# A change to a kernel

A Trainium2 kernel in Tile for eight cores. Each change is traced through the code before it is run; then its result is given, and at the end why.

## The inputs

From the reference program:

~~~python
kernel_name = 'mk_seq_preln_d1_jaxref_r4_cf9b87'
~~~

The reference program's inputs, by name, type and shape, before any split over the cores:

~~~text
L0_attn_input_tensor: bfloat16 [4, 1024, 256]
L0_attn_ln_gamma: bfloat16 [256]
L0_attn_ln_beta: bfloat16 [256]
L0_attn_W_in: bfloat16 [256, 1160]
L0_attn_b_in: bfloat16 [1160]
L0_attn_A_log: bfloat16 [8]
L0_attn_D_skip: bfloat16 [8]
L0_attn_dt_bias: bfloat16 [8]
L0_attn_W_out: bfloat16 [512, 256]
L0_attn_b_out: bfloat16 [256]
L0_ffn_Wr: bfloat16 [8, 256]
L0_ffn_br: bfloat16 [8]
L0_ffn_Wl1: bfloat16 [8, 256, 1024]
L0_ffn_bl1: bfloat16 [8, 1024]
L0_ffn_Wl2: bfloat16 [8, 512, 256]
L0_ffn_bl2: bfloat16 [8, 256]
L0_ffn_biases_N: bfloat16 [8]
~~~

## The kernel

This version passes the check below. Parts that the changes do not touch are left out, as marked.

~~~python
import concourse.bass as bass
from concourse import mybir
F32 = mybir.dt.float32
BF = mybir.dt.bfloat16
ACT = mybir.ActivationFunctionType
OP = mybir.AluOpType
EPS = 1e-5
NT = 4
ORDERED = {mybir.EngineType.PE, mybir.EngineType.Activation, mybir.EngineType.DVE, mybir.EngineType.Pool}
def input_shard_spec():
    return {"L0_attn_input_tensor": (("core_a", "core_b"), "hbm", None)}
def kernel(tc, ins, outs):
    nc = tc.nc
    V, S, G, PE = nc.vector, nc.scalar, nc.gpsimd, nc.tensor
    out = outs[0]
    x = ins["L0_attn_input_tensor"]
    W_in, W_out = ins["L0_attn_W_in"], ins["L0_attn_W_out"]
    Wl1, Wl2 = ins["L0_ffn_Wl1"], ins["L0_ffn_Wl2"]
    with (
        tc.sbuf_pool(name="const", bufs=1) as cp,
        tc.sbuf_pool(name="work", bufs=2) as wp,
        tc.psum_pool(name="ps", bufs=1) as pp,
    ):
        def ps_t():
            return pp.tile([128, 1024], BF, tag="pt", name="pt", bufs=2)
        def ps_m(shape=(128, 512)):
            return pp.tile(list(shape), F32, tag="mm", name="mm", bufs=6)
        x_sb = cp.tile([128, NT, 256], BF, name="x_sb")
        xv = x[:, :, :].rearrange("b (c p) d -> p (b c) d", p=128)
        nc.sync.dma_start(out=x_sb[:, 0:2, :], in_=xv[:, 0:2, :])
        nc.scalar.dma_start(out=x_sb[:, 2:4, :], in_=xv[:, 2:4, :])
        w_in = cp.tile([128, 2, 1160], BF, name="w_in")
        w_inv = W_in[:, :].rearrange("(k p) n -> p k n", p=128)
        nc.scalar.dma_start(out=w_in[:, :, 512:1160], in_=w_inv[:, :, 512:1160])
        vec = cp.tile([4, 128], BF, name="vec")
        nc.sync.dma_start(out=vec[0:2, :], in_=ins["L0_attn_ln_gamma"][:].rearrange("(k p) -> k p", p=128))
        nc.sync.dma_start(out=vec[2:4, :], in_=ins["L0_attn_ln_beta"][:].rearrange("(k p) -> k p", p=128))
        srow = cp.tile([1, 32], BF, name="srow")
        nc.sync.dma_start(out=srow[:, 0:8], in_=ins["L0_attn_A_log"][:].unsqueeze(0))
        nc.sync.dma_start(out=srow[:, 8:16], in_=ins["L0_attn_D_skip"][:].unsqueeze(0))
        ones = cp.tile([128, 512], BF, name="ones")
        V.memset(ones[:], 1.0)
        o128 = ones[:, 0:128]
        mhalf = cp.tile([128, 4], F32, name="mhalf")
        V.memset(mhalf[:], -0.5)
        one1 = cp.tile([128, 1], F32, name="one1")
        V.memset(one1[:], 0.0)
        brow = cp.tile([128, 1160], BF, name="brow")
        V.memset(brow[:], 0.0)
        nc.sync.dma_start(out=brow[0:1, :], in_=ins["L0_attn_b_in"][:].unsqueeze(0))
        nc.sync.dma_start(out=brow[1:2, 1152:1160], in_=ins["L0_attn_dt_bias"][:].unsqueeze(0))
        w_cc = cp.tile([128, 2, 128], BF, name="w_cc")
        b_cc = cp.tile([128, 128], BF, name="b_cc")
        V.memset(b_cc[:], 0.0)
        for g in range(2):
            nc.sync.dma_start(out=w_cc[:, :, g * 64 : (g + 1) * 64], in_=w_inv[:, :, 1088:1152])
            nc.sync.dma_start(out=b_cc[0:1, g * 64 : (g + 1) * 64], in_=ins["L0_attn_b_in"][1088:1152].unsqueeze(0))
# ... lines 58 to 66 stand in the diff
            nc.sync.dma_start(
                out=wl1[:, 2 * q : 2 * q + 2, :, :],
                in_=Wl1[2 * q : 2 * q + 2, :, :].rearrange("e (k p) n -> p e k n", p=128),
            )
            nc.sync.dma_start(
                out=wl2[:, 2 * q : 2 * q + 2, :, :],
                in_=Wl2[2 * q : 2 * q + 2, :, :].rearrange("e (k p) n -> p e k n", p=128),
            )
        vec2 = cp.tile([64, 128], BF, name="vec2")
        wr = cp.tile([8, 256], BF, name="wr")
        bo = cp.tile([128, 272], BF, name="bo")
        V.memset(bo[:], 0.0)
        nc.sync.dma_start(out=bo[0:1, 0:256], in_=ins["L0_attn_b_out"][:].unsqueeze(0))
        nc.sync.dma_start(out=bo[0:1, 256:264], in_=ins["L0_ffn_br"][:].unsqueeze(0))
        nc.sync.dma_start(out=bo[0:1, 264:272], in_=ins["L0_ffn_br"][:].unsqueeze(0))
        nc.sync.dma_start(out=bo[1:2, 264:272], in_=ins["L0_ffn_biases_N"][:].unsqueeze(0))
        nc.sync.dma_start(out=wr[:], in_=ins["L0_ffn_Wr"][:, :])
        nc.sync.dma_start(out=vec2[:, :], in_=ins["L0_ffn_bl1"][:, :].rearrange("e (m p) -> (e m) p", p=128))
        load_experts(0)
        ident = cp.tile([128, 128], BF, name="ident")
        triU = cp.tile([128, 128], BF, name="triU")
        triS = cp.tile([128, 128], BF, name="triS")
        m1 = cp.tile([128, 128], BF, name="m1")
        triX = cp.tile([128, 128, 8], BF, name="triX")
        iotaX = cp.tile([128, 64, 8], BF, name="iotaX")
        flags = cp.tile([128, 2], F32, name="flags")
        V.memset(flags[:, 0:1], 0.0)
        V.memset(flags[:, 1:2], 1.0)
        st = cp.tile([128, NT, 6], F32, name="st")
        mv = cp.tile([128, NT, 2], F32, name="mv")
        rv = cp.tile([128, NT], F32, name="rv")
        u = cp.tile([128, NT, 256], BF, name="u")
        nT = cp.tile([128, 2, 512], BF, name="nT")
        vcol = cp.tile([128, 4], F32, name="vcol")
        bc = cp.tile([128, 16], F32, name="bc")
        eA = cp.tile([128, 8], F32, name="eA")
        D_bc = cp.tile([128, 8], BF, name="D_bc")
        dmy = cp.tile([128, 1], F32, name="dmy")
        dt = cp.tile([128, NT, 8], F32, name="dt")
        a = cp.tile([128, NT, 8], BF, name="a")
        ecs = cp.tile([128, 152], F32, name="ecs")
        dtw = cp.tile([128, 2, NT, 8], F32, name="dtw")
        xwF = cp.tile([128, NT, 8, 64], BF, name="xwF")
        DI = cp.tile([128, 8, 128], BF, name="DI")
        xs = cp.tile([128, NT, 8, 64], BF, name="xs")
        xw = cp.tile([128, 3, 8, 64], BF, name="xw")
        dtx = cp.tile([128, NT, 8, 64], BF, name="dtx")
        Bt = cp.tile([128, NT, 64], BF, name="Bt")
        BT = cp.tile([64, 512], BF, name="BT")
        CT = cp.tile([128, 512], BF, name="CT")
        dec = cp.tile([128, NT, 4], F32, name="dec")
        pdec = cp.tile([128, NT, 4], F32, name="pdec")
        H = cp.tile([128, 3, 256], F32, name="H")
        hp = cp.tile([128, 256], BF, name="hp")
        hb = cp.tile([128, NT, 256], BF, name="hb")
        Fb = cp.tile([128, 256], BF, name="Fb")
        aU = cp.tile([128, NT, 128, 8], BF, name="aU")
        M = cp.tile([128, NT, 8, 128], BF, name="M")
        sz = cp.tile([128, NT, 512], BF, name="sz")
        r1 = cp.tile([128, NT], F32, name="r1")
        nm1 = cp.tile([128, NT], F32, name="nm1")
        base = cp.tile([128, NT, 256], F32, name="base")
        every = cp.tile([128, 8, 256], BF, name="every")
        vcol2 = cp.tile([128, 64], F32, name="vcol2")
        wrT = cp.tile([128, 2, 16], BF, name="wrT")
        x1 = cp.tile([128, NT, 256], F32, name="x1")
        n2 = cp.tile([128, NT, 256], BF, name="n2")
        x2 = cp.tile([128, NT, 256], BF, name="x2")
        s2 = cp.tile([128, NT, 6], F32, name="s2")
        m2 = cp.tile([128, NT, 2], F32, name="m2")
        def spin(n, w=512):
            pw = ps_m()
            for _ in range(n):
                PE.matmul(pw[:, 0:w], lhsT=o128, rhs=ones[:, 0:w], start=True, stop=True)
        def tok(k, c):
            return nT[:, k, c * 128 : (c + 1) * 128]
        def proj(dst, c, lo, hi):
            PE.matmul(dst, lhsT=tok(0, c), rhs=w_in[:, 0, lo:hi], start=True, stop=False)
            PE.matmul(dst, lhsT=tok(1, c), rhs=w_in[:, 1, lo:hi], start=False, stop=False)
            PE.matmul(dst, lhsT=o128, rhs=brow[:, lo:hi], start=False, stop=True)
        def rows(t):
            return t.rearrange("p h d -> p (h d)")
        with tc.manual_schedule(engines=ORDERED):
# ... lines 150 to 152 left out
            G.iota(iotaX[:], pattern=[[1, 64], [0, 8]], base=-256, channel_multiplier=0,
                   allow_small_or_imprecise_dtypes=True)
            G.affine_select(out=ident[:], in_=o128, compare_op=OP.is_equal, fill=0.0, base=0,
                            pattern=[[-1, 128]], channel_multiplier=1)
            G.affine_select(out=triU[:], in_=o128, compare_op=OP.is_ge, fill=0.0, base=0,
                            pattern=[[1, 128]], channel_multiplier=-1)
            G.affine_select(out=m1[:], in_=o128, compare_op=OP.is_gt, fill=0.0, base=0,
                            pattern=[[-1, 128]], channel_multiplier=1)
            S.activation(out=dmy[:], in_=one1[:], func=ACT.Exp)
            for c in range(NT):
                V.bn_stats(out=st[:, c, :], in_=x_sb[:, c, :])
                if c % 2:
                    V.bn_aggr(out=mv[:, c - 1, :], in_=st[:, c - 1, :])
                    V.bn_aggr(out=mv[:, c, :], in_=st[:, c, :])
                    hs = slice(c - 1, c + 1)
                    V.tensor_scalar(out=rv[:, hs], in0=mv[:, hs, 1], scalar1=1.0 + EPS, scalar2=EPS * EPS,
                                    op0=OP.mult, op1=OP.add)
                    G.tensor_tensor(out=rv[:, hs], in0=rv[:, hs], in1=mhalf[:, 0:2], op=OP.pow)
            spin(6)
            pb = ps_m()
            PE.matmul(pb[:, 0:16], lhsT=ones[0:1, 0:128], rhs=srow[:, 0:16], start=True, stop=True)
            pt = ps_t()
            PE.transpose(pt[:, 0:4], vec[:, :], ident[0:4, 0:4])
            V.tensor_copy(out=vcol[:], in_=pt[:, 0:4])
            V.tensor_copy(out=bc[:], in_=pb[:, 0:16])
            V.tensor_copy(out=D_bc[:], in_=pb[:, 8:16])
            V.tensor_scalar(out=r1[:], in0=mv[:, :, 1], scalar1=EPS, scalar2=None, op0=OP.add)
            S.activation(out=eA[:], in_=bc[:, 0:8], func=ACT.Exp)
            S.activation(out=dmy[:], in_=eA[:, 0:1], func=ACT.Softplus)
            G.tensor_copy(out=triX[:], in_=triU[:].unsqueeze(2).to_broadcast([128, 128, 8]))
            G.tensor_tensor(out=r1[:], in0=r1[:], in1=mhalf[:], op=OP.pow)
            G.tensor_tensor(out=DI[:], in0=ident[:].unsqueeze(1).to_broadcast([128, 8, 128]),
                            in1=D_bc[:].unsqueeze(2).to_broadcast([128, 8, 128]), op=OP.mult)
            G.affine_select(out=triS[:], in_=o128, compare_op=OP.is_gt, fill=0.0, base=0,
                            pattern=[[1, 128]], channel_multiplier=-1)
            for hf in range(2):
                pt = ps_t()
                ptv = pt[:].rearrange("p (k t) -> p k t", k=2)
                for c in (2 * hf, 2 * hf + 1):
                    V.tensor_scalar(out=u[:, c, :], in0=x_sb[:, c, :], scalar1=mv[:, c, 0:1],
                                    scalar2=rv[:, c : c + 1], op0=OP.subtract, op1=OP.mult)
                for c in range(2):
                    for k in range(2):
                        PE.transpose(ptv[:, k, c * 128 : (c + 1) * 128],
                                     u[:, 2 * hf + c, k * 128 : (k + 1) * 128], ident[:])
                V.tensor_scalar(out=nT[:, 0, hf * 256 : (hf + 1) * 256], in0=ptv[:, 0, 0:256],
                                scalar1=vcol[:, 0:1], scalar2=vcol[:, 2:3], op0=OP.mult, op1=OP.add)
                S.activation(out=nT[:, 1, hf * 256 : (hf + 1) * 256], in_=ptv[:, 1, 0:256], func=ACT.Identity,
                             scale=vcol[:, 1:2], bias=vcol[:, 3:4])
                if hf == 0:
                    spin(3)
            px = {}
            def x_proj(c):
                px[c] = ps_m()
                proj(px[c][:], c, 512, 1024)
            pdt = ps_m()
            for c in (0, 1):
                proj(pdt[:, c * 8 : c * 8 + 8], c, 1152, 1160)
            x_proj(0)
            for c in (2, 3):
                proj(pdt[:, c * 8 : c * 8 + 8], c, 1152, 1160)
            S.activation(out=dt[:].rearrange("p c h -> p (c h)"), in_=pdt[:, 0:32], func=ACT.Softplus)
            V.scalar_tensor_tensor(out=a[:], in0=dt[:], scalar=-1.0, in1=eA[:].unsqueeze(1).to_broadcast([128, NT, 8]),
                                   op0=OP.mult, op1=OP.mult)
            x_proj(1)
            pBt = ps_m()
            for c in range(2):
                proj(pBt[:, c * 64 : (c + 1) * 64], c, 1024, 1088)
            pcs = ps_m()
            av = a[:].rearrange("p c h -> p (c h)")
            PE.matmul(pcs[:, 96:128], lhsT=m1[:], rhs=av, start=True, stop=False)
            for d in (1, 2, 3):
                PE.matmul(pcs[:, 96 : 128 - 8 * d], lhsT=o128, rhs=av[:, 8 * d : 32], start=False, stop=(d == 3))
            PE.matmul(pcs[:, 0:32], lhsT=triU[:], rhs=av, start=True, stop=True)
            PE.matmul(pcs[:, 32:64], lhsT=m1[:], rhs=av, start=True, stop=True)
            PE.matmul(pcs[:, 64:96], lhsT=o128, rhs=av, start=True, stop=True)
            for d in (1, 2, 3):
                PE.matmul(pcs[:, 120 + 8 * d : 152], lhsT=o128, rhs=av[:, 0 : 32 - 8 * d], start=(d == 1),
                          stop=(d == 3))
            S.activation(out=ecs[:], in_=pcs[:, 0:152], func=ACT.Exp)
            def ec(b, c):
                return ecs[:, 32 * b + 8 * c : 32 * b + 8 * c + 8]
            def a_tri(q, c):
                q.tensor_tensor(out=aU[:, c], in0=triX[:], in1=a[:, c, :].unsqueeze(1).to_broadcast([128, 128, 8]),
# ... lines 237 to 256 stand in the diff
                    PE.matmul(pF[64 * g : 64 * g + 64, 0:256], lhsT=Bt[:, c, :],
                              rhs=rows(xwF[:, c, 4 * g : 4 * g + 4, :]), start=(c == 0), stop=(c == 3))
            final_state(0)
            final_state(1)
            pB = ps_m()
            for k in range(2):
                PE.matmul(pB[0:64, :], lhsT=w_in[:, k, 1024:1088], rhs=nT[:, k, :], start=(k == 0), stop=False)
            PE.matmul(pB[0:64, :], lhsT=brow[:, 1024:1088], rhs=ones[:], start=False, stop=True)
            final_state(2)
            final_state(3)
            S.copy(out=Fb[:], in_=pF[:, 0:256])
            S.copy(out=BT[:], in_=pB[0:64, :])
# ... lines 269 to 277 stand in the diff
            for k in range(2):
# ... lines 279 to 344 stand in the diff
                                    op=OP.mult)
            def y_in(c):
                py[c] = ps_m()
                for h in range(8):
                    PE.matmul(py[c][:, h * 64 : (h + 1) * 64], lhsT=DI[:, h, :], rhs=xs[:, c, h, :], start=(h == 0),
                              stop=False)
                for h in range(8):
                    PE.matmul(py[c][:, h * 64 : (h + 1) * 64], lhsT=M[:, c, h, :], rhs=dtx[:, c, h, :], start=False,
                              stop=False)
# ... lines 354 to 359 stand in the diff
                for k in range(4):
                    PE.transpose(pt[:, k * 128 : (k + 1) * 128], ygs[c][:, k * 128 : (k + 1) * 128], ident[:])
# ... lines 362 to 379 stand in the diff
                r = R[hf]
                for c in (2 * hf, 2 * hf + 1):
                    V.bn_aggr(out=m2[:, c, :], in_=s2[:, c, :])
                r["rs"] = wp.tile([128, 2], F32, name="rs")
                V.tensor_scalar(out=r["rs"][:], in0=m2[:, 2 * hf : 2 * hf + 2, 1], scalar1=EPS, scalar2=None, op0=OP.add)
                G.tensor_tensor(out=r["rs"][:], in0=r["rs"][:], in1=mhalf[:, 0:2], op=OP.pow)
# ... lines 386 to 401 stand in the diff
                for i in range(2):
                    o = pr[:, i * 16 : i * 16 + 16]
                    PE.matmul(o, lhsT=o128, rhs=bo[:, 256:272], start=True, stop=False)
                    for k in range(2):
                        PE.matmul(o, lhsT=r["n2T"][:, k, i * 128 : (i + 1) * 128], rhs=wrT[:, k, :], start=False,
                                  stop=(k == 1))
                mx = wp.tile([128, 2, 8], F32, name="mx")
                mk = r["mk"] = wp.tile([128, 2, 8], BF, name="mk")
                for i in range(2):
                    V.max(out=mx[:, i, :], in_=pr[:, i * 16 + 8 : i * 16 + 16])
                V.tensor_tensor(out=mk[:], in0=pr[:, 0:32].rearrange("p (i b e) -> p i b e", i=2, b=2)[:, :, 1, :],
                                in1=mx[:, :, 1:2].to_broadcast([128, 2, 8]), op=OP.is_ge)
            def r_slots(hf):
                r = R[hf]
                pk = ps_m()
                PE.matmul(pk[:, 0:16], lhsT=triS[:], rhs=rows(r["mk"][:]), start=True, stop=True)
                pos = wp.tile([128, 2, 8], BF, name="pos")
                V.scalar_tensor_tensor(out=rows(pos[:]), in0=rows(r["mk"][:]), scalar=-256.0, in1=pk[:, 0:16],
                                       op0=OP.mult, op1=OP.add)
                P = r["P"] = wp.tile([128, 2, 64, 8], BF, name="P")
                for i in range(2):
                    V.tensor_tensor(out=P[:, i], in0=iotaX[:],
                                    in1=pos[:, i, :].unsqueeze(1).to_broadcast([128, 64, 8]), op=OP.is_equal)
            def r_gates(hf):
                r = R[hf]
                ms = wp.tile([128, 2, 8], F32, name="ms")
                sS = wp.tile([128, 2], F32, name="sS")
                th = wp.tile([128, 2, 8], F32, name="th")
                for i in range(2):
                    sc = r["pr"][:, i * 16 : i * 16 + 8]
# ... lines 432 to 439 stand in the diff
                for i in range(2):
                    c = 2 * hf + i
                    for k in range(2):
                        pg = ps_m()
                        PE.matmul(pg[:], lhsT=n2[:, c, k * 128 : (k + 1) * 128], rhs=rows(r["P"][:, i]), start=True,
                                  stop=True)
                        src = pg[:].rearrange("p (c e) -> p e c", e=8)
                        if k:
                            S.copy(out=xg[:, :, k, i, :], in_=src)
                        else:
                            V.tensor_copy(out=xg[:, :, k, i, :], in_=src)
            def r_scatter(hf):
                r = R[hf]
                Pw = wp.tile([128, 2, 64, 8], BF, name="Pw")
                PT = r["PT"] = wp.tile([128, 8, 128], BF, name="PT")
                pt = ps_t()
                for i in range(2):
                    V.tensor_tensor(out=Pw[:, i], in0=r["P"][:, i],
                                    in1=r["ew"][:, i, :].unsqueeze(1).to_broadcast([128, 64, 8]), op=OP.mult)
# ... lines 459 to 464 stand in the diff
                pa, pb = ps_m(), ps_m()
                for m in range(4):
                    for k in range(2):
                        PE.matmul(pa[:, m * 128 : (m + 1) * 128], lhsT=wl1[:, e, k, m * 128 : (m + 1) * 128],
                                  rhs=xe[:, k, :], start=(k == 0), stop=(k == 1))
                for m in range(4):
                    for k in range(2):
                        PE.matmul(pb[:, m * 128 : (m + 1) * 128],
                                  lhsT=wl1[:, e, k, 512 + m * 128 : 512 + (m + 1) * 128],
                                  rhs=xe[:, k, :], start=(k == 0), stop=(k == 1))
                hT = hTs[hf, e] = wp.tile([128, 4, 128], BF, name="hT")
                for m in range(4):
                    sa = wp.tile([128, 128], BF, name="sa", bufs=4)
                    j = e * 8 + m
                    S.activation(out=sa[:], in_=pa[:, m * 128 : (m + 1) * 128], func=ACT.Silu,
                                 bias=vcol2[:, j : j + 1])
# ... lines 481 to 498 stand in the diff
                        c = 2 * hf + i
                        V.tensor_tensor(out=x2[:, c, :], in0=acc[hf][i][:, 0:256], in1=x1[:, c, :], op=OP.add)
            ov = out[:, :, :].rearrange("b s d -> (b s) d").rearrange("(r c p) d -> p r c d", r=8, p=128)
            def send(hf):
                ga = cp.tile([128, 8, 512], BF, name=f"ga{hf}")
                with tc.collective(replica_groups=[list(range(8))], shared_outs=[ga[:]], sems=1) as cc:
                    (recv,) = cc.sems
                    inc = cc.remote_dma_broadcast_einops(
                        ga[:], x2[:, 2 * hf : 2 * hf + 2, :].rearrange("p c d -> p (c d)"), remote_sem=recv,
                        repeat="R p f -> S p R f")
                    cc.wait_inc(recv, inc, acquire=[ga[:]])
                gv = ga[:].rearrange("p r (c d) -> p r c d", c=2)
                for i in range(2):
# ... lines 512 to 532 stand in the diff
                PE.transpose(pt[:, 64 + k * 8 : 72 + k * 8], wr[:, k * 128 : (k + 1) * 128], ident[0:8, 0:8])
# ... lines 534 to 571 stand in the diff
                if n < 16:
                    up(*steps[n])
                if n in hooks:
                    hooks[n]()
                if 1 <= n < 17:
                    down(*steps[n - 1])
                if n >= 2:
                    scat(*steps[n - 2])
                if n == 9:
                    send(0)
            send(1)
~~~

## The check

Each version is built for the chip and then run in the instruction-level simulator with its race detector on. The run must end, and the outputs must be finite and agree with the reference within bounds. A version can fail by a data race, a semaphore race, a deadlock, NaN or inf, wrong values, a read of memory that it has not written, or a refusal by the build. The simulator fills memory that was never written with NaN and refuses most reads of bytes that still belong to an earlier tile. Tile gives a tile its slot at its first write; tiles of one tag take their slots in the order in which the code first writes them, while other ready work may be reordered; a deadlock over slots is found when the kernel is built.

## Change 1, to the kernel above

~~~diff
--- before.py
+++ after.py
@@ -58,9 +58,8 @@
         nc.sync.dma_start(out=w_in[:, :, 0:512], in_=w_inv[:, :, 0:512])
         w_out = cp.tile([128, 4, 256], BF, name="w_out")
         nc.sync.dma_start(out=w_out[:], in_=W_out[:, :].rearrange("(k p) n -> p k n", p=128))
-        bl2 = cp.tile([128, 8, 256], BF, name="bl2")
-        nc.sync.dma_start(out=bl2[:].rearrange("p e d -> p (e d)"),
-                          in_=ins["L0_ffn_bl2"][:, :].rearrange("e d -> (e d)").partition_broadcast(128))
+        bl2 = cp.tile([8, 256], BF, name="bl2")
+        nc.sync.dma_start(out=bl2[:], in_=ins["L0_ffn_bl2"][:, :])
         wl1 = cp.tile([128, 8, 2, 1024], BF, name="wl1")
         wl2 = cp.tile([128, 8, 4, 256], BF, name="wl2")
         def load_experts(q):
@@ -237,20 +236,43 @@
                                 op=OP.mult)
             a_tri(V, 0)
             a_tri(G, 3)
+            V.scalar_tensor_tensor(out=nm1[:], in0=mv[:, :, 0], scalar=-1.0, in1=r1[:], op0=OP.mult, op1=OP.mult)
+            V.tensor_scalar(out=r1[:], in0=r1[:], scalar1=1.0, scalar2=None, op0=OP.add)
+            def d_mats(c):
+                Ls[c] = wp.tile([128, 8, 128], BF, name="L", bufs=3)
+                for g in range(2):
+                    pD = ps_m()
+                    PE.matmul(pD[:], lhsT=m1[:], rhs=aU[:, c, 64 * g : 64 * g + 64, :].rearrange("p t h -> p (t h)"),
+                              start=True, stop=True)
+                    S.activation(out=Ls[c][:, :, 64 * g : 64 * g + 64], in_=pD[:].rearrange("p (t h) -> p h t", h=8),
+                                 func=ACT.Exp)
+            Ls = {}
             for b, k in ((0, 3), (1, 1)):
                 V.tensor_tensor(out=rows(dtw[:, b]), in0=rows(dt[:]), in1=ecs[:, 32 * k : 32 * k + 32], op=OP.mult)
             for c in (2, 3):
                 proj(pBt[:, c * 64 : (c + 1) * 64], c, 1024, 1088)
             S.copy(out=rows(Bt[:]), in_=pBt[:, 0:256])
-            for c in range(NT):
-                if c >= 2:
-                    x_proj(c)
+            def xw_final(c):
                 V.tensor_tensor(out=xwF[:, c], in0=px[c][:].rearrange("p (h d) -> p h d", h=8),
                                 in1=dtw[:, 0, c, :].unsqueeze(2).to_broadcast([128, 8, 64]), op=OP.mult)
                 S.copy(out=rows(xs[:, c]), in_=px[c][:])
-                if c < 3:
-                    G.tensor_tensor(out=xw[:, c], in0=xs[:, c],
-                                    in1=dtw[:, 1, c, :].unsqueeze(2).to_broadcast([128, 8, 64]), op=OP.mult)
+            def xw_chunk(c):
+                G.tensor_tensor(out=xw[:, c], in0=xs[:, c],
+                                in1=dtw[:, 1, c, :].unsqueeze(2).to_broadcast([128, 8, 64]), op=OP.mult)
+            def dtx_of(c):
+                G.tensor_tensor(out=dtx[:, c], in0=xs[:, c],
+                                in1=dt[:, c, :].unsqueeze(2).to_broadcast([128, 8, 64]), op=OP.mult)
+            x_proj(2)
+            for c in (1, 2, 3):
+                for g in range(2):
+                    ps = slice(64 * g, 64 * g + 64)
+                    G.tensor_copy(out=pdec[ps, c], in_=ecs[ps, 120 + 8 * c + 4 * g : 124 + 8 * c + 4 * g])
+            d_mats(0)
+            x_proj(3)
+            for c in range(NT):
+                xw_final(c)
+            xw_chunk(0)
+            xw_chunk(1)
             pF = ps_m()
             def final_state(c):
                 for g in range(2):
@@ -269,9 +291,7 @@
             V.tensor_copy(out=dec[0:64], in_=ecs[0:64, 64:96].rearrange("p (c h) -> p c h", h=8)[:, :, 0:4])
             V.tensor_copy(out=dec[64:128], in_=ecs[64:128, 64:96].rearrange("p (c h) -> p c h", h=8)[:, :, 4:8])
             a_tri(V, 1)
-            for e in (2, 4, 6):
-                V.tensor_copy(out=wl1[0:1, e, 0, 0:1], in_=Fb[0:1, 0:1])
-                V.tensor_copy(out=wl2[0:1, e, 0, 0:1], in_=Fb[0:1, 0:1])
+            V.tensor_copy(out=wl1[0:1, 2, 0, 0:1], in_=Fb[0:1, 0:1])
             for q in (1, 2, 3):
                 load_experts(q)
             pC = ps_m()
@@ -279,66 +299,52 @@
                 PE.matmul(pC[:], lhsT=w_cc[:, k, :], rhs=nT[:, k, :], start=(k == 0), stop=False)
             PE.matmul(pC[:], lhsT=b_cc[:], rhs=ones[:], start=False, stop=True)
             S.copy(out=CT[:], in_=pC[:])
-            with tc.collective(replica_groups=[list(range(8))], shared_outs=[every[:]], sems=1) as cc:
-                (recv,) = cc.sems
-                inc = cc.remote_dma_broadcast_einops(every[:], Fb[:], remote_sem=recv, repeat="R p f -> S p R f")
-                for c in range(NT):
-                    G.tensor_tensor(out=dtx[:, c], in0=xs[:, c],
-                                    in1=dt[:, c, :].unsqueeze(2).to_broadcast([128, 8, 64]), op=OP.mult)
-                for c in (1, 2, 3):
-                    for g in range(2):
-                        ps = slice(64 * g, 64 * g + 64)
-                        G.tensor_copy(out=pdec[ps, c], in_=ecs[ps, 120 + 8 * c + 4 * g : 124 + 8 * c + 4 * g])
-                cc.wait_inc(recv, inc, acquire=[every[:]])
             def decay(c):
                 cs = slice(c * 128, (c + 1) * 128)
-                L = wp.tile([128, 8, 128], BF, name="L")
-                for g in range(2):
-                    pD = ps_m()
-                    PE.matmul(pD[:], lhsT=m1[:], rhs=aU[:, c, 64 * g : 64 * g + 64, :].rearrange("p t h -> p (t h)"),
-                              start=True, stop=True)
-                    S.activation(out=L[:, :, 64 * g : 64 * g + 64], in_=pD[:].rearrange("p (t h) -> p h t", h=8),
-                                 func=ACT.Exp)
                 pG = ps_m()
                 PE.matmul(pG[:, 0:128], lhsT=BT[:, cs], rhs=CT[0:64, cs], start=True, stop=True)
                 Gm = wp.tile([128, 128], BF, name="Gm")
                 V.tensor_tensor(out=Gm[:], in0=pG[:, 0:128], in1=triU[:], op=OP.mult)
-                V.tensor_tensor(out=M[:, c, :, :], in0=L[:], in1=Gm[:].unsqueeze(1).to_broadcast([128, 8, 128]),
+                V.tensor_tensor(out=M[:, c, :, :], in0=Ls[c][:], in1=Gm[:].unsqueeze(1).to_broadcast([128, 8, 128]),
                                 op=OP.mult)
             def h4(t):
                 return t.rearrange("p (h d) -> p h d", h=4)
+            pSs = {}
+            def state_mm(c):
+                pSs[c] = ps_m()
+                for g in range(2):
+                    PE.matmul(pSs[c][64 * g : 64 * g + 64, 0:256], lhsT=Bt[:, c, :],
+                              rhs=rows(xw[:, c, 4 * g : 4 * g + 4, :]), start=True, stop=True)
             def state(c):
-                pS = ps_m()
-                for g in range(2):
-                    PE.matmul(pS[64 * g : 64 * g + 64, 0:256], lhsT=Bt[:, c, :],
-                              rhs=rows(xw[:, c, 4 * g : 4 * g + 4, :]), start=True, stop=True)
                 if c == 0:
-                    V.tensor_copy(out=H[:, 0, :], in_=pS[:, 0:256])
+                    V.tensor_copy(out=H[:, 0, :], in_=pSs[c][:, 0:256])
                 else:
                     t = wp.tile([128, 4, 64], F32, name="ht", bufs=5)
                     V.tensor_tensor(out=t[:], in0=h4(H[:, c - 1, :]),
                                     in1=dec[:, c, :].unsqueeze(2).to_broadcast([128, 4, 64]), op=OP.mult)
-                    V.tensor_tensor(out=H[:, c, :], in0=rows(t[:]), in1=pS[:, 0:256], op=OP.add)
+                    V.tensor_tensor(out=H[:, c, :], in0=rows(t[:]), in1=pSs[c][:, 0:256], op=OP.add)
             hts = {}
             def receive():
                 V.tensor_scalar(out=hp[:].unsqueeze(1),
                                 in0=every[:].rearrange("p (b z) f -> p b z f", z=2)[:, bass.ds(slot, 1), 0, :],
                                 scalar1=flags[:, bass.ds(half, 1)], scalar2=None, op0=OP.mult)
-                for c in (1, 2, 3):
-                    hts[c] = wp.tile([128, 4, 64], F32, name="ht", bufs=5)
-                    G.tensor_tensor(out=hts[c][:], in0=h4(hp[:]),
-                                    in1=pdec[:, c, :].unsqueeze(2).to_broadcast([128, 4, 64]), op=OP.mult)
+            def hp_decay(c):
+                hts[c] = wp.tile([128, 4, 64], F32, name="ht", bufs=5)
+                G.tensor_tensor(out=hts[c][:], in0=h4(hp[:]),
+                                in1=pdec[:, c, :].unsqueeze(2).to_broadcast([128, 4, 64]), op=OP.mult)
             def make_hb(c):
                 V.tensor_tensor(out=hb[:, c, :], in0=rows(hts[c][:]), in1=H[:, c - 1, :], op=OP.add)
-            tis, py, ygs, yTs = {}, {}, {}, {}
-            def inter(c):
+            tis, py, ygs, yTs, pIs, pos_ = {}, {}, {}, {}, {}, {}
+            def inter_mm(c):
                 cs = slice(c * 128, (c + 1) * 128)
-                pI = [ps_m(), ps_m()]
-                tis[c] = wp.tile([128, 8, 64], BF, name="ti", bufs=4)
+                pIs[c] = [ps_m(), ps_m()]
                 for g in range(2):
                     ps = slice(64 * g, 64 * g + 64)
                     st_in = hb[ps, c, :] if c else hp[ps, :]
-                    PE.matmul(pI[g][:, 0:256], lhsT=CT[ps, cs], rhs=st_in, start=True, stop=True)
+                    PE.matmul(pIs[c][g][:, 0:256], lhsT=CT[ps, cs], rhs=st_in, start=True, stop=True)
+            def inter(c):
+                pI = pIs[c]
+                tis[c] = wp.tile([128, 8, 64], BF, name="ti", bufs=4)
                 for g in range(2):
                     V.tensor_tensor(out=tis[c][:, 4 * g : 4 * g + 4, :], in0=h4(pI[g][:, 0:256]),
                                     in1=ec(0, c)[:, 4 * g : 4 * g + 4].unsqueeze(2).to_broadcast([128, 4, 64]),
@@ -354,6 +360,7 @@
             def y_out(c):
                 PE.matmul(py[c][:], lhsT=ident[:], rhs=rows(tis[c][:]), start=False, stop=True)
                 ygs[c] = wp.tile([128, 512], BF, name="yg")
+            def y_gate(c):
                 V.tensor_tensor(out=ygs[c][:], in0=py[c][:], in1=sz[:, c, :], op=OP.mult)
             def t_stage(c):
                 pt = ps_t()
@@ -362,18 +369,26 @@
                 yTs[c] = wp.tile([128, 4, 128], BF, name="yT")
                 S.copy(out=yTs[c][:].rearrange("p k t -> p (k t)"), in_=pt[:, 0:512])
             def base_of(c):
-                G.tensor_scalar(out=base[:, c, :], in0=x_sb[:, c, :], scalar1=r1[:, c : c + 1],
-                                scalar2=nm1[:, c : c + 1], op0=OP.mult, op1=OP.add)
+                if c < 2:
+                    S.activation(out=base[:, c, :], in_=x_sb[:, c, :], func=ACT.Identity, scale=r1[:, c : c + 1],
+                                 bias=nm1[:, c : c + 1])
+                else:
+                    G.tensor_scalar(out=base[:, c, :], in0=x_sb[:, c, :], scalar1=r1[:, c : c + 1],
+                                    scalar2=nm1[:, c : c + 1], op0=OP.mult, op1=OP.add)
+            pz = {}
+            def z_proj(c):
+                pz[c] = ps_m()
+                proj(pz[c][:], c, 0, 512)
             def z_gate(c):
-                pz = ps_m()
-                proj(pz[:], c, 0, 512)
-                S.activation(out=sz[:, c, :], in_=pz[:], func=ACT.Silu)
+                S.activation(out=sz[:, c, :], in_=pz[c][:], func=ACT.Silu)
             def o_stage(c):
                 po = ps_m()
                 for k in range(4):
                     PE.matmul(po[:, 0:256], lhsT=yTs[c][:, k, :], rhs=w_out[:, k, :], start=(k == 0), stop=False)
                 PE.matmul(po[:, 0:256], lhsT=o128, rhs=bo[:, 0:256], start=False, stop=True)
-                V.tensor_tensor(out=x1[:, c, :], in0=po[:, 0:256], in1=base[:, c, :], op=OP.add)
+                pos_[c] = po
+            def x_stage(c):
+                V.tensor_tensor(out=x1[:, c, :], in0=pos_[c][:, 0:256], in1=base[:, c, :], op=OP.add)
                 V.bn_stats(out=s2[:, c, :], in_=x1[:, c, :])
             R = {0: {}, 1: {}}
             def r_stats(hf):
@@ -386,16 +401,23 @@
             def r_norm(hf):
                 r = R[hf]
                 n2T = r["n2T"] = wp.tile([128, 2, 256], BF, name="n2T")
-                pt = ps_t()
                 for i in range(2):
                     c = 2 * hf + i
                     V.tensor_scalar(out=n2[:, c, :], in0=x1[:, c, :], scalar1=m2[:, c, 0:1],
                                     scalar2=r["rs"][:, i : i + 1], op0=OP.subtract, op1=OP.mult)
+            def r_trans(hf):
+                r = R[hf]
+                n2T = r["n2T"]
+                for i in range(2):
+                    c = 2 * hf + i
+                    pt = ps_t()
                     for k in range(2):
-                        PE.transpose(pt[:, k * 256 + i * 128 : k * 256 + (i + 1) * 128],
-                                     n2[:, c, k * 128 : (k + 1) * 128], ident[:])
-                V.tensor_copy(out=n2T[:, 0, :], in_=pt[:, 0:256])
-                S.copy(out=n2T[:, 1, :], in_=pt[:, 256:512])
+                        PE.transpose(pt[:, k * 128 : (k + 1) * 128], n2[:, c, k * 128 : (k + 1) * 128], ident[:])
+                    src = pt[:, 0:256].rearrange("p (k t) -> p k t", k=2)
+                    if i:
+                        S.copy(out=n2T[:, :, i * 128 : (i + 1) * 128], in_=src)
+                    else:
+                        V.tensor_copy(out=n2T[:, :, i * 128 : (i + 1) * 128], in_=src)
             def r_top(hf):
                 r = R[hf]
                 pr = r["pr"] = ps_m()
@@ -432,8 +454,10 @@
                     V.scalar_tensor_tensor(out=ms[:, i, :], in0=sc, scalar=-0.5, in1=r["mk"][:, i, :], op0=OP.mult,
                                            op1=OP.mult, accum_out=sS[:, i : i + 1])
                     S.activation(out=th[:, i, :], in_=sc, func=ACT.Tanh, bias=sS[:, i : i + 1])
-                r["ew"] = wp.tile([128, 2, 8], BF, name="ew")
-                V.tensor_scalar(out=r["ew"][:], in0=th[:], scalar1=0.5, scalar2=0.5, op0=OP.mult, op1=OP.add)
+                ew = wp.tile([128, 2, 8], F32, name="ew")
+                V.tensor_scalar(out=ew[:], in0=th[:], scalar1=0.5, scalar2=0.5, op0=OP.mult, op1=OP.add)
+                r["ew"] = wp.tile([128, 2, 8], BF, name="gw")
+                V.tensor_tensor(out=r["ew"][:], in0=ew[:], in1=r["mk"][:], op=OP.mult)
             def r_gather(hf):
                 r = R[hf]
                 xg = r["xg"] = wp.tile([128, 8, 2, 2, 64], BF, name="xg")
@@ -459,6 +483,11 @@
                     for e in range(8):
                         PE.transpose(pt[64 * i : 64 * i + 64, e * 128 : (e + 1) * 128], Pw[:, i, :, e], ident[:])
                 S.copy(out=PT[:].rearrange("p e t -> p (e t)"), in_=pt[:])
+                gT = r["gT"] = wp.tile([8, 2, 128], BF, name="gT")
+                pt = ps_t()
+                for i in range(2):
+                    PE.transpose(pt[0:8, i * 128 : (i + 1) * 128], r["ew"][:, i, :], ident[:])
+                S.copy(out=gT[:].rearrange("p i t -> p (i t)"), in_=pt[0:8, 0:256])
             xs_, ys, hTs, acc = {}, {}, {}, {}
             def up(hf, e):
                 xe = R[hf]["xg"][:, e].rearrange("p k i c -> p k (i c)")
@@ -481,18 +510,20 @@
                     V.scalar_tensor_tensor(out=hT[:, m, :], in0=pb[:, m * 128 : (m + 1) * 128],
                                            scalar=vcol2[:, j + 4 : j + 5], in1=sa[:], op0=OP.add, op1=OP.mult)
             def down(hf, e):
-                p = ps_m()
+                p = pp.tile([128, 512], F32, tag="pt", name="pd", bufs=2)
                 hT = hTs.pop((hf, e))
                 for m in range(4):
                     PE.matmul(p[:, 0:256], lhsT=hT[:, m, :], rhs=wl2[:, e, m, :], start=(m == 0), stop=(m == 3))
                 ys[hf, e] = wp.tile([128, 256], BF, name="ys", bufs=3)
-                V.tensor_tensor(out=ys[hf, e][:], in0=p[:, 0:256], in1=bl2[:, e, :], op=OP.add)
+                S.copy(out=ys[hf, e][:], in_=p[:, 0:256])
             def scat(hf, e):
                 if e == 0:
                     acc[hf] = [ps_m(), ps_m()]
+                    for i in range(2):
+                        PE.matmul(acc[hf][i][:, 0:256], lhsT=R[hf]["gT"][:, i, :], rhs=bl2[:], start=True, stop=False)
                 for i in range(2):
                     ps = slice(64 * i, 64 * i + 64)
-                    PE.matmul(acc[hf][i][:, 0:256], lhsT=R[hf]["PT"][ps, e, :], rhs=ys[hf, e][ps, :], start=(e == 0),
+                    PE.matmul(acc[hf][i][:, 0:256], lhsT=R[hf]["PT"][ps, e, :], rhs=ys[hf, e][ps, :], start=False,
                               stop=(e == 7))
                 if e == 7:
                     for i in range(2):
@@ -512,21 +543,50 @@
                     q = nc.sync if i else nc.scalar
                     q.dma_start(out=ov[:, :, 2 * hf + i], in_=gv[:, :, i])
             a_tri(V, 2)
-            decay(0)
-            state(0)
-            decay(1)
+            with tc.collective(replica_groups=[list(range(8))], shared_outs=[every[:]], sems=1) as cc:
+                (recv,) = cc.sems
+                inc = cc.remote_dma_broadcast_einops(every[:], Fb[:], remote_sem=recv, repeat="R p f -> S p R f")
+                xw_chunk(2)
+                dtx_of(0)
+                dtx_of(1)
+                d_mats(1)
+                state_mm(0)
+                decay(0)
+                state(0)
+                d_mats(2)
+                state_mm(1)
+                decay(1)
+                d_mats(3)
+                cc.wait_inc(recv, inc, acquire=[every[:]])
             receive()
+            hp_decay(1)
+            dtx_of(2)
+            inter_mm(0)
+            z_proj(0)
+            state(1)
+            state_mm(2)
+            z_proj(1)
             inter(0)
-            state(1)
+            z_gate(0)
+            y_in(0)
+            y_out(0)
+            make_hb(1)
+            hp_decay(2)
+            dtx_of(3)
+            hp_decay(3)
+            base_of(2)
+            base_of(3)
+            y_gate(0)
+            inter_mm(1)
+            z_gate(1)
+            base_of(0)
+            y_in(1)
+            t_stage(0)
+            inter(1)
+            y_out(1)
             decay(2)
-            make_hb(1)
-            inter(1)
-            state(2)
-            decay(3)
-            make_hb(2)
-            inter(2)
-            make_hb(3)
-            inter(3)
+            z_proj(2)
+            y_gate(1)
             pt = ps_t()
             PE.transpose(pt[:, 0:64], vec2[:, :], ident[0:64, 0:64])
             for k in range(2):
@@ -534,38 +594,42 @@
             V.tensor_copy(out=vcol2[:], in_=pt[:, 0:64])
             V.tensor_copy(out=wrT[:].rearrange("p k (b e) -> p k b e", b=2),
                           in_=pt[:, 64:80].rearrange("p (k e) -> p k e", k=2).unsqueeze(2).to_broadcast([128, 2, 2, 8]))
-            V.scalar_tensor_tensor(out=nm1[:], in0=mv[:, :, 0], scalar=-1.0, in1=r1[:], op0=OP.mult, op1=OP.mult)
-            V.tensor_scalar(out=r1[:], in0=r1[:], scalar1=1.0, scalar2=None, op0=OP.add)
-            z_gate(0)
-            z_gate(1)
-            for c in range(NT):
-                base_of(c)
-            y_in(0)
+            base_of(1)
+            o_stage(0)
             z_gate(2)
-            y_in(1)
+            t_stage(1)
+            make_hb(2)
+            x_stage(0)
+            z_proj(3)
+            inter_mm(2)
+            state(2)
+            o_stage(1)
             z_gate(3)
-            y_out(0)
-            t_stage(0)
-            y_out(1)
-            o_stage(0)
+            inter(2)
+            x_stage(1)
+            r_stats(0)
             y_in(2)
-            t_stage(1)
             y_out(2)
-            o_stage(1)
-            r_stats(0)
+            decay(3)
+            make_hb(3)
+            r_norm(0)
+            y_gate(2)
+            r_trans(0)
+            inter_mm(3)
             y_in(3)
+            r_top(0)
             t_stage(2)
+            inter(3)
+            r_slots(0)
             y_out(3)
-            r_norm(0)
             o_stage(2)
+            y_gate(3)
+            r_gather(0)
+            x_stage(2)
             t_stage(3)
-            r_top(0)
-            o_stage(3)
-            r_slots(0)
-            r_stats(1)
-            r_gather(0)
             r_gates(0)
-            hooks = {0: lambda: r_scatter(0), 2: lambda: r_norm(1), 3: lambda: r_top(1), 4: lambda: r_slots(1),
+            hooks = {0: lambda: (o_stage(3), x_stage(3), r_stats(1), r_scatter(0)), 1: lambda: r_norm(1),
+                     2: lambda: r_trans(1), 3: lambda: r_top(1), 4: lambda: r_slots(1),
                      5: lambda: r_gather(1), 6: lambda: (r_gates(1), r_scatter(1))}
             steps = [(hf, e) for hf in range(2) for e in range(8)]
             for n in range(18):
~~~

### Trace

1. The hunks, in order.
 - Hunk 1: `bl2` shrinks from [128, 8, 256] to [8, 256], with a plain DMA.
 - Hunk 2: `nm1`/`r1` move up; `d_mats` fills `Ls[c]` (tag L, bufs=3) through two "mm" banks; `xw`, `dtx`, `pdec` become helpers in a new order.
 - Hunk 3: of six one-element writes to `wl1`/`wl2`, only `wl1[0:1, 2, 0, 0:1]` stays.
 - Hunk 4: the first collective moves down; `state_mm`, `inter_mm`, `hp_decay` split off.
 - Hunks 5 and 6: `y_gate`, `z_proj`, `x_stage` split off; `base_of` uses ScalarE for c < 2.
 - Hunk 7: `r_trans` uses one "pt" tile per i.
 - Hunk 8: `ew` becomes F32, and masked gates go to "gw".
 - Hunk 9: `gT` [8, 2, 128] is added.
 - Hunk 10: `down` takes its PSUM from tag "pt"; `acc` starts with a K=8 bias matmul.
 - Hunks 11 and 12: new issue order, and `hooks` gains entry 1.

2. Hunk 1. DRAM [8, 256] goes to SBUF [8, 256] in BF with matching shapes. The only reader is `rhs=bl2[:]` in `scat`; `down` no longer reads it. Space: 4096 to 512 bytes, against +2048 for the third L buffer, about +1024 for two `gT`, and small gates. The growth is about nil.

3. Early moves. Does any reader need the old `r1`? `nm1` reads `r1` before `r1 + 1.0` on VectorE, and `base_of` runs far later, so the formula is unchanged. `pdec` reads `ecs` up to column 148+4 = 152, the tile's width, after the Exp that writes all 152. `Ls = {}` is bound before `d_mats(0)` runs. `d_mats(0)` needs `aU[:, 0]`, which `a_tri(V, 0)` writes before it.

4. "mm" slots (6) before the collective. Counting, in program order, tiles whose last use is still ahead: `pdt` closes at Softplus and `pcs` at Exp. px0, px1, pBt remain; `S.copy(out=rows(Bt[:])...)` closes pBt. px2 makes 3, and the pDs of `d_mats(0)` make at most 5 and close there. px3 makes 4, and `xw_final` frees all. Then `pF`, `pB`, `pC` make at most 3, each with a ScalarE copy. A serial program-order execution therefore fits.

5. "mm" slots in the new block. D1a/b close inside `d_mats(1)`. pS0, pG0: 2, then both closed. D2 closes, pS1: 1, pG1: 2 then 1, D3 makes 3 then 1. `inter_mm(0)`: pS1 + 2 = 3; pz0: 4; `state(1)` gives 3; pS2: 4; pz1: 5. `inter(0)` leaves pz0, pS2, pz1; `z_gate(0)` leaves 2; py0: 3; `y_gate(0)` leaves 2. `inter_mm(1)`: 4; `z_gate(1)`: 3; py1: 4; `inter(1)`: 2; pG2: 3 then 2; pz2: 3; `y_gate(1)`: 2. Never above 6.

6. Continuing. po0: 3; `z_gate(2)`, `x_stage(0)` leave pS2; pz3: 2; pI2: 4; `state(2)`: 3; po1: 4; `z_gate(3)`, `inter(2)`, `x_stage(1)`: 0. py2, pG3: 2, then 0 after `y_gate(2)`. pI3: 2; py3: 3; pr0: 4; `inter(3)`: 2; pk: 3 then 2; po2: 3; `y_gate(3)`, then pg: 3 at most; `x_stage(2)`, `r_gates(0)`: 0. Loop: pa/pb 2 per `up`; acc held from n=2 to n=9; pr1 held from n=3 to n=6. At n=4, `up` makes 2+1+2 = 5. At n=10, acc[1] starts after acc[0] closed at n=9. No slot cycle.

7. Other tags. "pt", 2 slots, each one 2048-byte bank for either shape: each user copies out at once (`t_stage`, `r_trans`, both halves of `r_scatter` and `down` among them), so one is live. "L": L3's first write needs L0 free, and `decay(0)` precedes `d_mats(3)`. "yg": yg2 comes after `t_stage(0)`, yg3 after `t_stage(1)`. "yT": `o_stage(0)` and `o_stage(1)` precede `t_stage(2)`, and `o_stage(2)` precedes `t_stage(3)`. "ht": hts1 is read by `make_hb(1)`; at most four live of five.

8. Producers before readers. M: `decay(2)` before `y_in(2)`, `decay(3)` before `y_in(3)`. dtx: 0 and 1 in the collective, 2 before `y_in(2)`, 3 before `y_in(3)`. sz: each `z_gate(c)` before `y_gate(c)`. base: 2, 3, 0, 1 all before their `x_stage`. `hb`: `make_hb(2)` needs H[:, 1] from `state(1)`; `make_hb(3)` needs `state(2)`; both precede. `r_stats(0)` follows `x_stage(1)`; `r_stats(1)` follows `x_stage(3)` in hook 0, `r_norm(1)` is hook 1, `r_trans(1)` hook 2. `r_gather(1)` at n=5 precedes `up(1, 0)` at n=8. All close.

9. Collective. `every` is read only by `receive()`, after `cc.wait_inc(recv, inc, acquire=[every[:]])`. Can work inside the block wait on the receive? `dtx_of(0)`, `dtx_of(1)`, `xw_chunk(2)` need xs, dt and dtw, already made; `d_mats`, `decay` and `state(0)` do not touch `every`. Each core broadcasts `Fb` before it waits on the receive, so the waits on the receive do not deadlock the cores. The removed `wl1`/`wl2` touches only delayed loads; `up` and `down` read the DMA's bytes under Tile's dependency.

10. Operands. `base_of` on ScalarE takes [128, 1] F32 scale and bias pointers, legal. GpSimd's new operands are all SBUF. The `r["ew"]` transpose takes BF [128, 8] into BF `pt[0:8, 128 columns]`, and the copy reads exactly `pt[0:8, 0:256]`, both written; 128-element runs are even and word-aligned.

11. Values. Before, bias entered each ys and was scattered with P times the gate; now `gT.T @ bl2` adds sum over e of gate × bl2. An unselected expert has ew = 0.5·tanh + 0.5, not zero, but `in1=r["mk"][:]` zeroes it. P is zero there too: pos is a nonnegative count while iotaX spans -256 to -193. A selected token past 64 slots would already lose its expert term, so no new gap matters at a mean of 32 per 128 tokens.

12. Accumulation in `acc`. The bias matmul has start=True over columns 0:256 on all 128 partitions and comes first, so every later start=False adds; stop at e == 7. `gT` for hf=1 is written at n=6, before n=10.

13. Row tiles. Does acc[hf][1] get writes from different row tiles? Bias: `gT`/`bl2` at partitions 0-7. `scat` i=1: partitions 64-127. Both write one bank, and Tile's queue order alone is not enough across row tiles of one tiling mode. The Trainium skill's PSUM page measured the collision for different row tiles of one tiling mode; here K=8 and K=64 are different sizes. Between the two stands the i=0 matmul on partitions 0-63, whose rows include the bias matmul's, so it must follow the bias through those rows. The TensorE page has matmuls start and complete in program order. The i=1 matmul also needs `ys`, but that does not separate it from the bias. This lowers the risk without wholly closing it.

14. Weighing. Slots, producers, shapes and values close. The riskiest new access is the K=8 bias into acc[hf][1]. If anything fails, a reported bank conflict there is likeliest. The forecast is a pass.

Verdict before the run: it passes the check (chance of passing: 66 in 100).

### Result

The version passed the check.

## Why change 1 passed

A near version read memory that it had not written, or went out of bounds:

~~~text
concourse.bass_interp.WorkerFailure: Worker process crashed during simulation: 1 (exit code 1), 2 (exit code 1), 3 (exit code 1), 4 (exit code 1), 5 (exit code 1), 6 (exit code 1), 7 (exit code 1), 8 (exit code 1)
Worker 1 raised RuntimeError: Attempt to read data for sbuf tensor wrT_195 (id: 66) accessed memory that's uninitialized
(The other workers' errors are in this exception's `raised`, and on stderr.)
~~~

From that version to this one:

~~~diff
--- before.py
+++ after.py
@@ -588,4 +588,11 @@
             z_proj(2)
             y_gate(1)
+            pt = ps_t()
+            PE.transpose(pt[:, 0:64], vec2[:, :], ident[0:64, 0:64])
+            for k in range(2):
+                PE.transpose(pt[:, 64 + k * 8 : 72 + k * 8], wr[:, k * 128 : (k + 1) * 128], ident[0:8, 0:8])
+            V.tensor_copy(out=vcol2[:], in_=pt[:, 0:64])
+            V.tensor_copy(out=wrT[:].rearrange("p k (b e) -> p k b e", b=2),
+                          in_=pt[:, 64:80].rearrange("p (k e) -> p k e", k=2).unsqueeze(2).to_broadcast([128, 2, 2, 8]))
             base_of(1)
             o_stage(0)
@@ -621,11 +628,4 @@
             x_stage(2)
             t_stage(3)
-            pt = ps_t()
-            PE.transpose(pt[:, 0:64], vec2[:, :], ident[0:64, 0:64])
-            for k in range(2):
-                PE.transpose(pt[:, 64 + k * 8 : 72 + k * 8], wr[:, k * 128 : (k + 1) * 128], ident[0:8, 0:8])
-            V.tensor_copy(out=vcol2[:], in_=pt[:, 0:64])
-            V.tensor_copy(out=wrT[:].rearrange("p k (b e) -> p k b e", b=2),
-                          in_=pt[:, 64:80].rearrange("p (k e) -> p k e", k=2).unsqueeze(2).to_broadcast([128, 2, 2, 8]))
             r_gates(0)
             hooks = {0: lambda: (o_stage(3), x_stage(3), r_stats(1), r_scatter(0)), 1: lambda: r_norm(1),
~~~

The place where the near version broke is the router weight table `wrT`. `r_top(0)` reads it as `rhs=wrT[:, k, :]`, and change 1 moves that call forward, among the `y_in(3)` and `inter(3)` work. The only printed write of `wrT` is the `V.tensor_copy(out=wrT[:].rearrange(...)` from `pt[:, 64:80]`, in the block that also fills `vcol2`. This version keeps the block between `y_gate(1)` and `base_of(1)`, ahead of `r_top(0)`, so the copy is traced first and the matmul depends on it.

The near version moved the whole block to after `t_stage(3)`, just before `r_gates(0)`, and so after `r_top(0)`. The first read then had no earlier writer, and the later copy could only be ordered after that read. Its message names the tensor: "sbuf tensor wrT_195 ... accessed memory that's uninitialized". `vcol2` was not at risk there, because its printed reader is `up`, which starts after `r_gates(0)`.

The deciding rule comes from the check and the message: a matmul whose `rhs` reads unwritten memory, as `r_top(0)` reads `wrT` there, is refused. Tile follows the order in which the code writes conflicting accesses to a tile; it does not bring a later producer forward past an earlier reader of that tile. The other risks (slots, masked gates, the values of the bias through `gT`) close as the trace counted them; the row-tile question of step 13 stays open, as that step says.

The trace in hindsight. The forecast was right, but the trace never tested `wrT`: step 8 lists M, `dtx`, `sz`, `base` and `hb`, and omits both `wrT` and `vcol2`. The forecast therefore rested on an incomplete list of producers. Recounted, the slot totals of steps 4 to 6 hold, with a peak of 5 of 6 "mm" slots. Step 1 has a false detail: `pdec` does not become a helper; its loop stays inline and only moves up. Step 14 called the K=8 bias matmul the riskiest access, while the near run broke at `wrT`. Step 13's claim that the i=0 matmul "must follow the bias through those rows" is an inference; the pass shows no reported conflict in the simulator and settles nothing about the chip.

To carry over. When a change reorders helper calls around a fixed setup block, list every tensor that block writes, such as `wrT` and `vcol2`, and check that each first reader still comes after it in the code.
